# A change to a kernel

A Trainium2 kernel in raw Bass. Each change is traced through the code before it is run; then its result is given, and at the end why.

## The inputs

The reference program's inputs, by name, type and shape:

~~~text
x: float32 [4, 1024, 256]
ctx_1024: float32 [4, 77, 256]
mask_BxS2_bf1: bool [4, 77]
g_xattn: float32 [1]
g_ffn: float32 [1]
L0_xattn_wq_w: float32 [256, 256]
L0_xattn_wq_b: float32 [256]
L0_xattn_wk_w: float32 [256, 256]
L0_xattn_wk_b: float32 [256]
L0_xattn_wv_w: float32 [256, 256]
L0_xattn_wv_b: float32 [256]
L0_xattn_wo_w: float32 [256, 256]
L0_xattn_wo_b: float32 [256]
L0_ffn_wf: float32 [256, 256]
L0_ffn_uf: float32 [256, 256]
L0_ffn_bf: float32 [256]
L0_ffn_wi: float32 [256, 256]
L0_ffn_ui: float32 [256, 256]
L0_ffn_bi: float32 [256]
L0_ffn_wc: float32 [256, 256]
L0_ffn_uc: float32 [256, 256]
L0_ffn_bc: float32 [256]
L0_ffn_wo: float32 [256, 256]
L0_ffn_uo: float32 [256, 256]
L0_ffn_bo: float32 [256]
L0_ffn_in_c: float32 [256]
~~~

## The kernel

This version passes the check below. Parts that the changes do not touch are left out, as marked.

~~~python
from contextlib import ExitStack
import concourse.bass as bass
from concourse import mybir
ALU = mybir.AluOpType
ACT = mybir.ActivationFunctionType
AX = mybir.AxisListType
F32 = mybir.dt.float32
F32R = mybir.dt.float32r
BF16 = mybir.dt.bfloat16
U8 = mybir.dt.uint8
P = 128
B, N, D, H, DH, NK, TOPK = 4, 1024, 256, 16, 16, 77, 64
KD = D // P
T = B * N // P
IT = T // 2
IB = N // (2 * P)
HK = H * NK
DROP = NK - TOPK
HB = 6
KW = 10
KEY_COLS = ((0, 4), (4, KW))
# ... lines 22 to 24 left out
HC = P // DH
KC = (HK + P - 1) // P
VW = 3 * (DH + 1)
BIG = 2.0 ** 126
EPS = 1e-5
def chunk_heads(c):
    first = c * P // NK
    return first, (min((c + 1) * P, HK) - 1) // NK - first + 1
def rows(c):
    return min(P, HK - c * P)
def at_least(eng, sem, n, most=None):
    if isinstance(n, int):
        if most is not None:
            n = min(n, most)
        if n <= 0:
            return
    eng.wait_ge(sem, n)
def hold(eng, held, sem, n, most=None):
    if isinstance(n, int):
        at_least(eng, sem, n, most)
        return
    eng.wait_ge(sem, n)
# ... lines 47 to 50 left out
            slot(i, u)
def own_banks(k):
    return isinstance(k, int) and k == IT - 2
def slot_is(i, n):
# ... lines 55 to 60 stand in the diff
    return not isinstance(t, int) or 0 <= t < n
FIRST, LAST = 0, IT + 1
LN1_GROUPS = ((0, 2), (2, 4), (4, 8)) + tuple((s, s + 1) for s in range(8, T))
AHEAD = 8
WARM = 9
FIRST_PIECES = ((2, 12, H), (0, 0, HB), (1, HB, 2 * HB))
# ... lines 67 to 69 left out
def build(nc, x, ctxT, mask, w_attn, w_ffn, cols, brows, gates, out):
    x_rows = x.rearrange("b n d -> (b n) d")
    out_rows = out.rearrange("b n d -> (b n) d")
    with ExitStack() as stack:
# ... lines 74 to 77 left out
        def sem(name):
            return stack.enter_context(nc.semaphore(name))
        xres = sb("xres", [P, T, D])
        hpre = sb("hpre", [P, IT, 2, D])
        state = sb("state", [P, KD, N])
        state_h = sb("state_h", [P, 3, KD, 2 * P], F32R)
        state_l = sb("state_l", [P, 3, KD, 2 * P], F32R)
        kbd = sb("kbd", [P, B, KW, NK])
        vbd = sb("vbd", [P, B, KC, VW])
        wa = sb("wa", [P, 2, KD, D])
        wfh, wfl = sb("wfh", [P, 8, KD, D], F32R), sb("wfl", [P, 8, KD, D], F32R)
        col = sb("col", [P, 7, KD])
# ... lines 90 to 92 left out
        gcol = sb("gcol", [P, 2])
        tg = sb("tg", [P, 2])
        tgbo = sb("tgbo", [P, D])
        ident = sb("ident", [P, P])
        mbias = sb("mbias", [P, B, NK], BF16)
        first_row = sb("first_row", [P, P], BF16)
        anyk = sb("anyk", [P, B])
        escale = sb("escale", [P, B])
# ... lines 101 to 103 left out
        warm = sb("warm", [P, 4 * P], BF16)
# ... lines 105 to 110 left out
        kept = sb("kept", [P, 2, H, NK])
        negmin = sb("negmin", [P, 2, H])
        top1 = sb("top1", [P, H, 8])
        top2 = sb("top2", [P, H, 8])
        probT = sb("probT", [P, 2, KC, P])
        rden = sb("rden", [P, H])
        ctxs = sb("ctxs", [P, H * (DH + 1)])
# ... lines 118 to 126 left out
        sel = stage[0:NK, o:o + HK]
        o += HK
        hmask = stage[:, o:o + KC * H].rearrange("p (c h) -> p c h", h=H)
        o += KC * H
        cmask = stage[:, o:o + HC]
        o += HC
        kmask = stage[:, o:o + KW]
        o += KW
        ctx_in = stage[:, o:o + KD * B * NK].rearrange("p (k n) -> p k n", k=KD)
        o += KD * B * NK
        wkv = stage[:, o:o + 2 * KD * D].rearrange("p (a k d) -> p a k d", a=2, k=KD)
        o += 2 * KD * D
        mask8 = stage[:, o:o + B * NK // 4].bitcast(U8).rearrange("p (b n) -> p b n", b=B)
        keysT = probT[:, 0, 0:5, :].rearrange("p c n -> p (c n)")[:, 0:KD * B * NK]
        keysT = keysT.rearrange("p (m b n) -> p m b n", m=KD, b=B)
        vals = probT[0:NK, 1, 0:8, :].rearrange("p c n -> p (c n)").rearrange("p (b d) -> p b d", b=B)
        ustate = neg[:].rearrange("p u h n -> p (u h n)")[:, 0:IB * 2 * D]
        ustate = ustate.rearrange("p (j u d) -> p j u d", j=IB, u=2)
        s_ps = ps("s_ps", [P, 3, 512])
        pt_ps = [ps(f"pt_ps{n}", [P, 512]) for n in range(2)]
        c_ps = ps("c_ps", [P, 512])
        o_ps = ps("o_ps", [P, 512])
        g_ps = ps("g_ps", [P, 512])
# ... lines 150 to 156 stand in the diff
        pool_set, dve_set, act_set = sem("pool_set"), sem("dve_set"), sem("act_set")
        keys_ps, keys_sb, kbd_set = sem("keys_ps"), sem("keys_sb"), sem("kbd_set")
        vals_ps, vals_sb = sem("vals_ps"), sem("vals_sb")
        vrow_ps, vrow_sb = sem("vrow_ps"), sem("vrow_sb")
        ln1_stat, ln1_var, ln1_eps, rstd1 = sem("ln1_stat"), sem("ln1_var"), sem("ln1_eps"), sem("rstd1")
        ln2_stat, ln2_var, ln2_eps, rstd2 = sem("ln2_stat"), sem("ln2_var"), sem("ln2_eps"), sem("rstd2")
        rs1_in, rs2_in, last_parts = sem("rs1_in"), sem("rs2_in"), sem("last_parts")
        last_h_in, last_l_in = sem("last_h_in"), sem("last_l_in")
        xhat_in, xT_ps, xT_in = sem("xhat_in"), sem("xT_ps"), sem("xT_in")
        q_ps, q_in = sem("q_ps"), sem("q_in")
        score_ps, raw_in, neg_in = sem("score_ps"), sem("raw_in"), sem("neg_in")
        min_in, top1_in, left_in, top2_in, top2_cut, kept_in = (
            sem("min_in"), sem("top1_in"), sem("left_in"), sem("top2_in"), sem("top2_cut"), sem("kept_in"))
        mag_in = sem("mag_in")
        probT_ps, probT_in, ctx_ps, ctxs_in, rden_in, ctxn_in = (
            sem("probT_ps"), sem("probT_in"), sem("ctx_ps"), sem("ctxs_in"), sem("rden_in"), sem("ctxn_in"))
        ctxT_ps, ctxT_in, attn_ps, attn_in, biased, x2_in = (
            sem("ctxT_ps"), sem("ctxT_in"), sem("attn_ps"), sem("attn_in"), sem("biased"), sem("x2_in"))
        yhat_in, yT_ps, yT_in, yTl_in = sem("yhat_in"), sem("yT_ps"), sem("yT_in"), sem("yTl_in")
        f_in, i_in = sem("f_in"), sem("i_in")
        wfh_in, wfl_in, state_h_in, state_l_in = (
            sem("wfh_in"), sem("wfl_in"), sem("state_h_in"), sem("state_l_in"))
        gate_ps, gate_done, old_part, input_part, state_in = (
            sem("gate_ps"), sem("gate_done"), sem("old_part"), sem("input_part"), sem("state_in"))
        u_ps, u_in, sum_in, last_sum_in, h_in, fin_in, stored = (
            sem("u_ps"), sem("u_in"), sem("sum_in"), sem("last_sum_in"), sem("h_in"), sem("fin_in"),
            sem("stored"))
# ... lines 184 to 192 left out
        def load(eng, i):
            at_least(eng, x_in[i % 4], 16 * (i // 4))
            eng.dma_start(xres[:, 2 * i:2 * i + 2, :],
                          x_rows[2 * P * i:2 * P * (i + 1), :].rearrange("(u p) d -> p u d", p=P)
                          ).then_inc(x_in[i % 4], 16)
# ... lines 198 to 211 stand in the diff
            sp.dma_start(wf, w_ffn.rearrange("a (k p) n -> p a k n", p=P)).then_inc(ffn_come, 16)
            for at, n, first in HEAD_RUNS:
                for h in range(at, at + n, 2):
                    row, k = h % HC * DH, h // HC
                    sp.dma_start(wa[row:row + 2 * DH, 1, k, :],
                                 w_attn[3, (first + h - at) * DH:(first + h - at + 2) * DH, :]).then_inc(wo_come, 16)
            for i in range(4, IT):
                load(sp, i)
            with sp.Fori(0, IB) as j:
                for b in range(B):
                    hold(sp, held, fin_in, B * j + b + 1)
                    sp.dma_start(out_rows[bass.ds(2 * P * (IB * b + j), 2 * P), :]
                                 .rearrange("(u p) d -> p u d", p=P),
                                 xres[:, bass.ds(2 * (IB * b + j), 2), :]).then_inc(stored, 16)
            sp.wait_ge(stored, 16 * IT)
        @block.gpsimd
        def _(pool):
            nc.gpsimd.memset(ident[:], 0.0).then_inc(pool_set, 1)
            nc.gpsimd.memset(cmask, 1.0).then_inc(pool_set, 1)
            nc.gpsimd.memset(hmask, 1.0).then_inc(pool_set, 1)
            nc.gpsimd.memset(minus_half[:], -0.5).then_inc(pool_set, 1)
# ... lines 233 to 237 left out
            pool.wait_ge(pool_set, 4)
            nc.gpsimd.affine_select(out=ident[:], in_=ident[:], compare_op=ALU.not_equal, fill=1.0, base=0,
                                    pattern=[[-1, P]], channel_multiplier=1).then_inc(pool_set, 1)
            nc.gpsimd.affine_select(out=cmask, in_=cmask, compare_op=ALU.is_ge, fill=0.0, base=0,
                                    pattern=[[-DH, HC]], channel_multiplier=1).then_inc(pool_set, 1)
            nc.gpsimd.affine_select(out=hmask, in_=hmask, compare_op=ALU.is_ge, fill=0.0, base=0,
                                    pattern=[[P, KC], [-NK, H]], channel_multiplier=1).then_inc(pool_set, 1)
            pool.wait_ge(pool_set, 7)
            nc.gpsimd.affine_select(out=cmask, in_=cmask, compare_op=ALU.is_ge, fill=0.0, base=DH - 1,
                                    pattern=[[DH, HC]], channel_multiplier=-1).then_inc(pool_set, 1)
            nc.gpsimd.affine_select(out=hmask, in_=hmask, compare_op=ALU.is_ge, fill=0.0, base=NK - 1,
                                    pattern=[[-P, KC], [NK, H]], channel_multiplier=-1).then_inc(pool_set, 1)
            pool.wait_ge(pool_set, 9)
            nc.gpsimd.tensor_tensor(kmask[:, 0:4], cmask[:, 0:4], cmask[:, 4:8], ALU.add).then_inc(pool_set, 1)
            nc.gpsimd.tensor_tensor(kmask[:, 4:6], cmask[:, 0:2], cmask[:, 6:8], ALU.add).then_inc(pool_set, 1)
            nc.gpsimd.tensor_copy(kmask[:, 6:KW], cmask[:, 2:6]).then_inc(pool_set, 1)
            def ones():
                for c in range(KC):
                    h0, nh = chunk_heads(c)
                    one = vbd[:, :, c, :].rearrange("p b (h d) -> p b h d", d=DH + 1)[:, :, 0:nh, DH]
                    nc.gpsimd.tensor_copy(one, hmask[:, c:c + 1, h0:h0 + nh].broadcast_to([P, B, nh])
                                          ).then_inc(pool_set, 1)
            def inverse_deviation(t, mv, ve, rs, nm, var_in, eps_in, rs_in, rstd, applied):
# ... lines 261 to 266 left out
                nc.gpsimd.tensor_scalar(nm[:], mv[:, 0:1], rs[:], -1.0, ALU.mult, ALU.mult).then_inc(rstd, 1)
# ... lines 268 to 272 left out
            def divide(s, v):
                at_least(pool, ctxT_ps, s - 1)
                pool.wait_ge(rden_in, s + 1)
                nc.gpsimd.tensor_tensor(ctxn[:, v].rearrange("p (h d) -> p h d", d=DH),
# ... lines 277 to 282 stand in the diff
                nc.gpsimd.tensor_scalar(ve1[:, lo:hi], mv1[:, lo:hi, 1], EPS, None, ALU.add).then_inc(ln1_eps, 1)
                pool.wait_ge(ln1_eps, n + 1)
                nc.gpsimd.tensor_tensor(rs1[:, lo:hi], ve1[:, lo:hi], minus_half[:].broadcast_to([P, hi - lo]),
                                        ALU.pow).then_inc(rs1_in, 1)
                pool.wait_ge(rs1_in, n + 1)
                nc.gpsimd.tensor_tensor(nm1[:, lo:hi], mv1[:, lo:hi, 0], rs1[:, lo:hi], ALU.mult).then_inc(ln1_nm, 1)
                pool.wait_ge(ln1_nm, n + 1)
                nc.gpsimd.tensor_scalar(nm1[:, lo:hi], nm1[:, lo:hi], -1.0, None, ALU.mult).then_inc(rstd1, 1)
            def add_bias(s):
                pool.wait_ge(xhat_in, s + 1)
                nc.gpsimd.tensor_tensor(xres[:, s], xres[:, s], tgbo[:], ALU.add).then_inc(biased, 1)
# ... lines 294 to 297 left out
            def slot(i, u):
# ... lines 299 to 308 left out
                if t + AHEAD - 1 in range(AHEAD, T):
                    first_deviations(ln1_group(t + AHEAD - 1))
# ... lines 311 to 318 left out
                if there(t + 1):
                    s, v = t + 1, 1 - u
                    at_least(pool, min_in, s)
                    nc.gpsimd.tensor_tensor(neg[:, v], neg[:, v],
                                            negmin[:, v].rearrange("p (h o) -> p h o", o=1)
                                            .broadcast_to([P, H, NK]), ALU.add).then_inc(neg_in, 1)
                if there(t - 1):
# ... lines 326 to 331 stand in the diff
                hold(pool, held, gate_done, 4 * k + 2)
                nc.gpsimd.tensor_scalar(gate_in[:, 1], gate_in[:, 1], 0.5, 0.5, ALU.mult, ALU.add
                                        ).then_inc(i_in, 1)
            def new_state(k):
# ... lines 336 to 338 left out
                nc.gpsimd.tensor_tensor(gate_in[:, 1], gate_in[:, 1], gate_in[:, 2], ALU.mult
# ... lines 340 to 343 left out
                nc.gpsimd.tensor_tensor(state[:, :, bass.ds((k % IB) * 2 * P, 2 * P)],
                                        gate_in[:, 0].rearrange("p (k n) -> p k n", k=KD),
                                        gate_in[:, 1].rearrange("p (k n) -> p k n", k=KD), ALU.add
                                        ).then_inc(state_in, 1)
            def old_part_of(k):
                hold(pool, held, gate_done, 4 * (k) + 1)
                nc.gpsimd.tensor_scalar(gate_in[:, 0], gate_in[:, 0], 0.5, 0.5, ALU.mult, ALU.add
                                        ).then_inc(f_in, 1)
                hold(pool, held, f_in, k + 1)
                nc.gpsimd.tensor_tensor(gate_in[:, 0].rearrange("p (k n) -> p k n", k=KD),
                                        gate_in[:, 0].rearrange("p (k n) -> p k n", k=KD),
                                        state[:, :, bass.ds(((k) % IB) * 2 * P, 2 * P)], ALU.mult
                                        ).then_inc(old_part, 1)
            def state_low(k):
                hold(pool, held, state_h_in, k + 1)
                nc.gpsimd.tensor_tensor(state_l[:, bass.ds(k % 2, 1)].rearrange("p o k n -> p (o k) n"),
                                        state[:, :, bass.ds((k % IB) * 2 * P, 2 * P)],
# ... lines 361 to 363 left out
            def last_sums(j):
                pool.wait_ge(u_in, j + 1)
                pool.wait_ge(gate_done, 4 * (IB * (B - 1) + j + 1))
                for b in range(SHARE[j], B):
# ... lines 368 to 383 stand in the diff
            old_part_of(IT - 1)
            input_gate(IT - 1)
            for j in range(2, IB):
                last_sums(j)
        @block.vector
        def _(dve):
            def spread(s):
                dve.wait_ge(x_in[s // 2 % 4], 16 * (s // 8 + 1))
                at_least(dve, ln1_var, s - 1)
                nc.vector.bn_stats(st1[:, s % 2], xres[:, s]).then_inc(ln1_stat, 1)
# ... lines 394 to 412 stand in the diff
                for at, n, first in HEAD_RUNS:
                    done = nc.vector.tensor_tensor(
                        vals[:, b:b + 2, at * DH:(at + n) * DH],
                        setup_banks[b // 2][0:NK, 0:2 * D].rearrange("p (b d) -> p b d", b=2)
                        [:, :, first * DH:(first + n) * DH],
                        brow[0:NK, 0:1, first * DH:(first + n) * DH].broadcast_to([NK, 2, n * DH]), ALU.add)
                done.then_inc(vals_sb, 1)
            def least(n):
                a, h0, h1 = FIRST_PIECES[n]
                dve.wait_ge(raw0_in, n + 1)
                nc.vector.tensor_reduce(negmin[:, 0, h0:h1], neg[:, 0, h0:h1], AX.X, ALU.min, negate=True
                                        ).then_inc(min0_in, 1)
            def from_least(n):
                a, h0, h1 = FIRST_PIECES[n]
                dve.wait_ge(min0_in, n + 1)
                return nc.vector.tensor_tensor(neg[:, 0, h0:h1], neg[:, 0, h0:h1],
                                               negmin[:, 0, h0:h1].rearrange("p (h o) -> p h o", o=1)
                                               .broadcast_to([P, h1 - h0, NK]), ALU.add)
            nc.vector.memset(warm[:], 0.0).then_inc(warm_set, 1)
# ... lines 432 to 435 left out
            dve.wait_ge(col_come, 16)
            nc.vector.tensor_scalar(kbias[:], col[:, 1], -0.25, None, ALU.mult).then_inc(dve_set, 1)
            nc.vector.tensor_scalar(half[:], col[:], 0.5, None, ALU.mult).then_inc(dve_set, 1)
            dve.wait_ge(mask_come, 16)
            nc.vector.tensor_scalar(mbias[:], mask8, -BIG, BIG, ALU.mult, ALU.add).then_inc(dve_set, 1)
# ... lines 441 to 468 stand in the diff
                return done
            def take_out(dst, top, u, heads):
                for h in heads:
                    done = nc.vector.match_replace(dst[:, u, h], top[:, h], neg[:, u, h], -BIG)
                return done
            def slot(i, u):
# ... lines 475 to 480 left out
                if there(t):
                    largest(top1, u, range(FIRST_HEADS, H)).then_inc(top1_in, 1)
                if there(t):
                    hold(dve, held, top1_in, t + 1)
                    take_out(neg, top1, u, range(BEFORE_STATS))
# ... lines 486 to 490 left out
                if there(t):
                    take_out(neg, top1, u, range(BEFORE_STATS, BEFORE_STATS + 3))
# ... lines 493 to 495 left out
                if there(t):
                    take_out(neg, top1, u, range(BEFORE_STATS + 3, H)).then_inc(left_in, 1)
# ... lines 498 to 502 left out
                if there(t):
                    hold(dve, held, left_in, t + 1)
                    largest(top2, u, range(H)).then_inc(top2_in, 1)
                if u == 0 and slot_is(i, IT):
                    sums(0)
# ... lines 508 to 518 stand in the diff
                    variance(t + AHEAD)
# ... lines 520 to 526 stand in the diff
                dve.wait_ge(last_h_in, j + 1)
                nc.vector.tensor_tensor(state_l[:, PART[j]], state[:, :, j * 2 * P:(j + 1) * 2 * P],
                                        state_h[:, PART[j]].bitcast(F32), ALU.subtract).then_inc(last_l_in, 1)
            def sums(j):
                dve.wait_ge(u_ps, j + 1)
                dve.wait_ge(kept_in, T)
                nc.vector.tensor_tensor(ustate[:, j], state_bank(j).rearrange("p (u d) -> p u d", u=2),
                                        brow[:, 2:3].broadcast_to([P, 2, D]), ALU.add).then_inc(u_in, 1)
                dve.wait_ge(u_in, j + 1)
                dve.wait_ge(gate_done, 4 * (IB * (B - 1) + j + 1))
                for b in range(SHARE[j]):
                    nc.vector.tensor_tensor(hpre[:, IB * b + j], hpre[:, IB * b + j], ustate[:, j], ALU.add
                                            ).then_inc(sum_in, 1)
            def finish(j):
                for b in range(B):
                    k = IB * b + j
                    dve.wait_ge(h_in, B * j + b + 1)
                    nc.vector.scalar_tensor_tensor(xres[:, 2 * k:2 * k + 2], hpre[:, k], tg[:, 1:2],
                                                   xres[:, 2 * k:2 * k + 2], ALU.mult, ALU.add
# ... lines 546 to 557 left out
            nc.vector.tensor_tensor(gate_in[:, 1], gate_in[:, 1], gate_in[:, 2], ALU.mult).then_inc(input_part, 1)
            dve.wait_ge(old_part, IT)
            dve.wait_ge(input_part, IT)
            nc.vector.tensor_tensor(state[:, :, N - 2 * P:N], gate_in[:, 0].rearrange("p (k n) -> p k n", k=KD),
                                    gate_in[:, 1].rearrange("p (k n) -> p k n", k=KD), ALU.add
                                    ).then_inc(state_in, 1)
            state_low(3)
            sums(2)
            sums(3)
            finish(2)
# ... lines 568 to 574 stand in the diff
                nc.scalar.activation(keysT[:, m].rearrange("p b n -> p (b n)"), s_ps[:, m, 0:B * NK],
                                     ACT.Identity, bias=kbias[:, m:m + 1], scale=-0.25).then_inc(keys_sb, 1)
            def normalise(s):
                at_least(act, xT_ps, s - 1)
# ... lines 579 to 581 left out
            def turned(s):
                act.wait_ge(xT_ps, s + 1)
                nc.scalar.activation(xT[:, :, s % 2, :],
                                     pt_ps[s % 2][:, 0:KD * P].rearrange("p (k n) -> p k n", k=KD),
                                     ACT.Copy).then_inc(xT_in, 1)
            def queries(i):
                act.wait_ge(q_ps, i + 1)
                for m in range(KD):
                    qa = nc.scalar.activation(qT[:, m].rearrange("p u n -> p (u n)"),
                                              c_ps[:, m * 2 * P:(m + 1) * 2 * P], ACT.Identity,
                                              bias=col[:, 0, m:m + 1])
                qa.then_inc(q_in, 1)
            def values(chunks):
                act.wait_ge(pool_set, 9)
                for c in chunks:
                    h0, nh = chunk_heads(c)
                    act.wait_ge(vrow_ps, c + 1)
                    for h in range(nh):
                        done = nc.scalar.activation(
                            vbd[0:rows(c), :, c, h * (DH + 1):h * (DH + 1) + DH],
                            setup_banks[c % 2][0:rows(c), 0:B * nh * DH].rearrange("p (b h d) -> p b h d", b=B, d=DH)
                            [:, :, h], ACT.Copy, scale=hmask[0:rows(c), c, h0 + h:h0 + h + 1])
                    done.then_inc(vrow_sb, 1)
            def weights_high(ns):
                act.wait_ge(ffn_come, 16)
                for n in ns:
                    nc.scalar.activation(wfh[:, n], wf[:, n], ACT.Copy).then_inc(wfh_in, 1)
            def first_raw():
                act.wait_ge(score_ps, 1)
                for a, h0, h1 in FIRST_PIECES:
                    nc.scalar.activation(neg[:, 0, h0:h1].rearrange("p h n -> p (h n)"),
                                         s_ps[:, a, 0:(h1 - h0) * NK], ACT.Copy).then_inc(raw0_in, 1)
            def exps(i, u, groups):
                s, v, b = 2 * i + u - 1, 1 - u, i // IB if u == 1 else (i - 1) // IB
                at_least(act, ctx_ps, s - 1)
# ... lines 617 to 628 left out
            def gate(k, g):
                hold(act, held, gate_ps, 4 * k + g + 1)
                if g == 3:
                    nc.scalar.activation(hpre[:, bass.ds(k, 1)].rearrange("p o u d -> p (o u d)"), c_ps[:],
                                         ACT.Copy).then_inc(gate_done, 1)
                    return
                for m in range(KD):
                    src = gate_bank(k, g)[:, m * 2 * P:(m + 1) * 2 * P]
                    if g < 2:
                        a = nc.scalar.activation(gate_in[:, g, m * 2 * P:(m + 1) * 2 * P], src, ACT.Tanh,
                                                 bias=half[:, 2 + g, m:m + 1], scale=0.5)
                    else:
# ... lines 641 to 646 stand in the diff
                nc.scalar.activation(state_h[:, bass.ds(k % 2, 1)].rearrange("p o k n -> p (o k) n"),
                                     state[:, :, bass.ds((k % IB) * 2 * P, 2 * P)], ACT.Copy
                                     ).then_inc(state_h_in, 1)
            def tanhs(j):
                for b in range(B):
                    if b < SHARE[j]:
                        act.wait_ge(sum_in, sum(SHARE[:j]) + b + 1)
                    else:
                        act.wait_ge(last_sum_in, B * j - sum(SHARE[:j + 1]) + b + 1)
                    nc.scalar.activation(hpre[:, IB * b + j], hpre[:, IB * b + j], ACT.Tanh).then_inc(h_in, 1)
            def slot(i, u):
                t = 2 * i + u
                k = i - 2
                if there(t - 2):
# ... lines 661 to 663 left out
                    nc.scalar.activation(attn[:], o_ps[:, D:2 * D], ACT.Copy, scale=tg[:, 0:1]).then_inc(attn_in, 1)
                if there(t - 1):
                    s, v = t - 1, 1 - u
                    at_least(act, kept_in, s + 1)
                    nc.scalar.activation(kept[:, v], kept[:, v], ACT.Abs).then_inc(mag_in, 1)
                if u == 0 and there(k, IT):
                    at_least(act, gate_ps, 4 * k)
                    at_least(act, yT_ps, k + 1)
                    nc.scalar.activation(yTh[:].rearrange("p k u n -> p (k u n)"), pt_ps[0][:], ACT.Copy)
                    nc.scalar.activation(yT[:].rearrange("p k u n -> p (k u n)"), pt_ps[0][:], ACT.Copy
# ... lines 674 to 677 left out
                if u == 1 and there(t + 3):
# ... lines 679 to 681 left out
                    nc.scalar.activation(xT[:, :, 0, :],
                                         pt_ps[0][:, 0:KD * P].rearrange("p (k n) -> p k n", k=KD),
                                         ACT.Copy).then_inc(xT_in, 1)
                if there(t + 1):
                    s, v = t + 1, 1 - u
                    at_least(act, kept_in, s - 1)
                    at_least(act, score_ps, s + 1)
                    flat = neg[:, v].rearrange("p h n -> p (h n)")
                    nc.scalar.activation(flat[:, 0:2 * HB * NK].rearrange("p (a n) -> p a n", a=2),
                                         s_ps[:, 0:2, 0:HB * NK], ACT.Copy)
                    nc.scalar.activation(flat[:, 2 * HB * NK:HK], s_ps[:, 2, 0:HK - 2 * HB * NK],
                                         ACT.Copy).then_inc(raw_in, 1)
                if u == 0 and there(t + 3):
# ... lines 695 to 697 left out
                    nc.scalar.activation(xT[:, :, 1, :],
                                         pt_ps[1][:, 0:KD * P].rearrange("p (k n) -> p k n", k=KD),
                                         ACT.Copy).then_inc(xT_in, 1)
# ... lines 701 to 714 stand in the diff
                    s = t - 2
                    at_least(act, yT_ps, i - 1)
# ... lines 717 to 727 stand in the diff
                    at_least(act, state_in, IB + k)
                    gate(k, 0)
                if u == 1 and slot_is(i, IT):
                    last_high(1)
                if there(t - 1):
# ... lines 733 to 735 left out
                    nc.scalar.activation(ctxnT[:, v].rearrange("p k n -> p (k n)"), o_ps[:, 0:KD * P],
                                         ACT.Copy).then_inc(ctxT_in, 1)
                if u == 1 and there(k, IT):
                    gate(k, 2)
                if u == 0 and slot_is(i, IT):
                    at_least(act, state_in, IB + k)
                    gate(k, 0)
                if u == 0 and there(i + 1, IT):
                    at_least(act, score_ps, 2 * i + 2)
                    at_least(act, q_ps, i + 2)
                    for m in range(KD):
                        qa = nc.scalar.activation(qT[:, m].rearrange("p u n -> p (u n)"),
                                                  c_ps[:, m * 2 * P:(m + 1) * 2 * P], ACT.Identity,
                                                  bias=col[:, 0, m:m + 1])
                    qa.then_inc(q_in, 1)
# ... lines 751 to 760 stand in the diff
                    tanhs(0)
            def last_high(j):
                act.wait_ge(state_in, IT + j + 1)
# ... lines 764 to 769 left out
                nc.scalar.activation(state_h[:, PART[j]], state[:, :, j * 2 * P:(j + 1) * 2 * P], ACT.Copy
# ... lines 771 to 777 left out
            act.wait_ge(row_come, 32)
            nc.scalar.activation(tg[:], gcol[:], ACT.Tanh).then_inc(act_set, 1)
            queries(0)
            normalise(2)
# ... lines 782 to 788 stand in the diff
            nc.scalar.activation(yTh[:].rearrange("p k u n -> p (k u n)"), pt_ps[0][:], ACT.Copy
                                 ).then_inc(yT_in, 1)
            last_high(2)
            tanhs(1)
            act.wait_ge(state_in, IB + IT - 1)
# ... lines 794 to 798 left out
            for j in range(2, IB):
                tanhs(j)
        @block.tensor
        def _(pe):
            mm = nc.tensor.matmul
            def warm_up():
                pe.wait_ge(warm_set, 1)
                for n in range(WARM):
                    mm(c_ps[:], warm[:, 0:P], warm[:], start=True, stop=True)
            def keys():
                pe.wait_ge(ctx_come, 32)
                for m in range(KD):
                    for k in range(KD):
                        last = mm(s_ps[:, m, 0:B * NK], wkv[:, 0, k, m * P:(m + 1) * P], ctx_in[:, k],
                                  start=(k == 0), stop=(k == KD - 1))
                    last.then_inc(keys_ps, 1)
            def values(b0, b1):
                pe.wait_ge(wv_come, 16)
                for b in range(b0, b1):
                    for k in range(KD):
                        last = mm(setup_banks[b // 2][0:NK, b % 2 * D:(b % 2 + 1) * D],
                                  ctx_in[:, k, b * NK:(b + 1) * NK], wkv[:, 1, k, :],
                                  start=(k == 0), stop=(k == KD - 1))
# ... lines 822 to 828 stand in the diff
                    at_least(pe, vrow_sb, c - 1)
                    mm(setup_banks[c % 2][0:rows(c), 0:B * nh * DH], sel[:, c * P:c * P + rows(c)],
                       vals[:, :, h0 * DH:(h0 + nh) * DH], start=True, stop=True).then_inc(vrow_ps, 1)
            def turn_xhat(s):
                pe.wait_ge(xhat_in, s + 1)
                at_least(pe, xT_in, s - 1)
                for m in range(KD):
                    last = nc.tensor.transpose(pt_ps[s % 2][:, m * P:(m + 1) * P],
                                               xhat[:, s % 2, m * P:(m + 1) * P], ident[:])
                last.then_inc(xT_ps, 1)
            def queries(i):
                pe.wait_ge(xT_in, 2 * i + 2)
                pe.wait_ge(wq_come, 16)
                for m in range(KD):
                    for kk in range(KD):
                        last = mm(c_ps[:, m * 2 * P:(m + 1) * 2 * P], wa[:, 0, kk, m * P:(m + 1) * P],
# ... lines 845 to 847 left out
            def transposes(s, u, groups):
                for g in groups:
                    at_least(pe, probT_in, 3 * s + (g == 2))
                    for c in range(4 * g, min(4 * g + 4, KC)):
                        last = nc.tensor.transpose(pt_ps[(u + g) % 2][0:rows(c), (c % 4) * P:(c % 4 + 1) * P],
                                                   kept[:, 1 - u].rearrange("p h n -> p (h n)")
                                                   [:, c * P:c * P + rows(c)], ident[:])
# ... lines 855 to 905 left out
            def masks(i, v):
                at_least(pe, raw_in, 2 * i + 1 + v)
                for a in range(3):
                    n = min(HB, H - HB * a)
                    r = slice(ROW_TILE * a, ROW_TILE * (a + 1))
                    mm(s_ps[:, a, 0:n * NK], first_row[r],
                       mbias[r, bass.ds((i + 1) // IB, 1), :].broadcast_to([ROW_TILE, n, NK]), start=True, stop=True)
            def scores(i, v):
                at_least(pe, q_in, i + 2)
                for r0, r1, m, c, n, a, o in SCORE_TILES:
                    last = mm(s_ps[:, a, o * NK:(o + n) * NK], qT[r0:r1, m, v],
                              kbd[r0:r1, (i + 1) // IB, c:c + n, :].rearrange("p h n -> p (h n)"), start=False, stop=True,
                              skip_group_check=True)
                last.then_inc(score_ps, 1)
            def slot(i, u):
# ... lines 921 to 925 left out
                    out_state(0)
                if there(t + 3):
                    at_least(pe, probT_in, 3 * (t - 1), 3 * T)
# ... lines 929 to 935 stand in the diff
                    at_least(pe, mag_in, t)
                    if u == 0:
                        at_least(pe, yT_in, k + 1, IT)
# ... lines 939 to 958 left out
                if there(t - 1):
                    s, v = t - 1, 1 - u
                    b = i // IB if u == 1 else (i - 1) // IB
                    at_least(pe, ctxs_in, s)
# ... lines 963 to 966 left out
                    for c in range(KC):
# ... lines 968 to 970 left out
                        last = mm(c_ps[:, h0 * (DH + 1):(h0 + nh) * (DH + 1)], probT[0:rows(c), v, c],
                                  vbd[0:rows(c), bass.ds(b, 1), c, 0:nh * (DH + 1)]
                                  .rearrange("p b n -> p (b n)"),
                                  start=(c == 0), stop=(c == KC - 1), skip_group_check=True)
                    last.then_inc(ctx_ps, 1)
# ... lines 976 to 982 left out
                if u == 0 and there(i + 1, IT):
                    at_least(pe, ctxs_in, t, T)
                    at_least(pe, gate_done, 4 * k)
                    queries(i + 1)
                if there(t - 1):
                    s, v = t - 1, 1 - u
                    at_least(pe, attn_in, s)
                    at_least(pe, ctxn_in, s + 1)
                    for m in range(KD):
                        last = nc.tensor.transpose(o_ps[:, m * P:(m + 1) * P], ctxn[:, v, m * P:(m + 1) * P],
                                                   ident[:])
# ... lines 994 to 1000 left out
                if there(t - 1):
                    s, v = t - 1, 1 - u
                    at_least(pe, ctxT_in, s + 1)
                    if s == 0:
                        pe.wait_ge(wo_come, 16 * H // 2)
# ... lines 1006 to 1009 left out
                if u == 1 and there(k, IT):
                    at_least(pe, ctxs_in, t, T)
                    at_least(pe, q_in, i + 2, IT)
                    out_input()
# ... lines 1014 to 1037 stand in the diff
            pe.wait_ge(probT_in, 3 * T)
            pe.wait_ge(yT_in, last_k)
            turn_yhat(last_k)
            out_state(1)
# ... lines 1042 to 1063 left out
def kernel(**inputs):
# ... lines 1065 to 1072 left out
    cols = ["L0_xattn_wq_b", "L0_xattn_wk_b", "L0_ffn_bf", "L0_ffn_bi", "L0_ffn_bc", "L0_ffn_bo", "L0_ffn_in_c"]
# ... lines 1074 to 1091 left out
~~~

## The check

Each version is built for the chip and then run in the instruction-level simulator with its race detector on. The run must end, and the outputs must be finite and agree with the reference within bounds. A version can fail by a data race, a semaphore race, a deadlock, NaN or inf, wrong values, a read of memory that it has not written, or a refusal by the build. The simulator fills memory that was never written with NaN and refuses most reads of bytes that still belong to an earlier tile.

## Change 1, to the kernel above

~~~diff
--- before.py
+++ after.py
@@ -55,6 +55,7 @@
     return isinstance(i, int) and i == n
 FIRST_HEADS = 12
 BEFORE_STATS = 4
+BEFORE_SUMS = 4
 PART = (2, 2, 0, 1)
 SHARE = (4, 3, 1, 1)
 def there(t, n=T):
@@ -150,7 +151,7 @@
         col_come, mask_come, row_come, ctx_come, wv_come, wq_come, wo_come, ffn_come = (
             sem("col_come"), sem("mask_come"), sem("row_come"), sem("ctx_come"), sem("wv_come"), sem("wq_come"),
             sem("wo_come"), sem("ffn_come"))
-        warm_set, raw0_in, min0_in = sem("warm_set"), sem("raw0_in"), sem("min0_in")
+        warm_set, raw0_in, min0_in, kbd0_set = sem("warm_set"), sem("raw0_in"), sem("min0_in"), sem("kbd0_set")
         x_in, held = [sem(f"x_in{n}") for n in range(4)], sem("held")
         ln1_nm = sem("ln1_nm")
         row_set = sem("row_set")
@@ -198,14 +199,12 @@
         block = stack.enter_context(nc.Block())
         @block.sync
         def _(sp):
+            load(sp, 0)
             sp.dma_start(ctx_in, ctxT.rearrange("(k p) n -> p k n", p=P)).then_inc(ctx_come, 16)
             sp.dma_start(wkv[:, 0], w_attn[0].rearrange("(k p) n -> p k n", p=P)).then_inc(ctx_come, 16)
-            sp.dma_start(col[:], cols.rearrange("p (a k) -> p a k", k=KD)).then_inc(col_come, 16)
-            sp.dma_start(mask8, mask.rearrange("p (b n) -> p b n", b=B)).then_inc(mask_come, 16)
+            sp.dma_start(wkv[:, 1], w_attn[1].rearrange("(k p) n -> p k n", p=P)).then_inc(wv_come, 16)
             sp.dma_start(wa[:, 0], w_attn[2].rearrange("(k p) n -> p k n", p=P)).then_inc(wq_come, 16)
-            sp.dma_start(wkv[:, 1], w_attn[1].rearrange("(k p) n -> p k n", p=P)).then_inc(wv_come, 16)
             load(sp, 1)
-            sp.dma_start(gcol[:], gates).then_inc(row_come, 16)
             sp.dma_start(brow[:], brows).then_inc(row_come, 16)
             load(sp, 2)
             load(sp, 3)
@@ -277,6 +276,21 @@
                                         ctxs[:].rearrange("p (h d) -> p h d", d=DH + 1)[:, :, 0:DH],
                                         rden[:].rearrange("p (h o) -> p h o", o=1).broadcast_to([P, H, DH]),
                                         ALU.mult).then_inc(ctxn_in, 1)
+            def set_up_keys():
+                pool.wait_ge(keys_sb, KD)
+                for b in range(1, B):
+                    for m in range(KD):
+                        c0, c1 = KEY_COLS[m]
+                        nc.gpsimd.tensor_tensor(kbd[:, b, c0:c1],
+                                                keysT[:, m, b:b + 1, :].broadcast_to([P, c1 - c0, NK]),
+                                                kmask[:, c0:c1].rearrange("p (h o) -> p h o", o=1)
+                                                .broadcast_to([P, c1 - c0, NK]), ALU.mult).then_inc(kbd_set, 1)
+            def set_up_state():
+                pool.wait_ge(col_come, 16)
+                for j in range(IB):
+                    nc.gpsimd.tensor_copy(state[:, :, j * 2 * P:(j + 1) * 2 * P],
+                                          col[:, 6, :].rearrange("p (k o) -> p k o", o=1)
+                                          .broadcast_to([P, KD, 2 * P])).then_inc(state_in, 1)
             def first_deviations(n):
                 lo, hi = LN1_GROUPS[n]
                 pool.wait_ge(ln1_var, hi)
@@ -326,6 +340,8 @@
                     divide(t - 1, 1 - u)
                 if there(t + 3):
                     add_bias(t + 3)
+                if t == 0:
+                    set_up_state()
                 if u == 0 and there(i - 1, IT):
                     state_low(i - 1)
             def input_gate(k):
@@ -368,16 +384,19 @@
                     nc.gpsimd.tensor_tensor(hpre[:, IB * b + j], hpre[:, IB * b + j], ustate[:, j], ALU.add
                                             ).then_inc(last_sum_in, 1)
             first_deviations(0)
-            ones()
             first_deviations(1)
+            set_up_keys()
+            nc.gpsimd.tensor_copy(sel.rearrange("k (h n) -> k h n", h=H),
+                                  ident[0:NK, 0:NK].rearrange("p (o n) -> p o n", o=1)
+                                  .broadcast_to([NK, H, NK])).then_inc(pool_set, 1)
+            first_deviations(2)
             pool.wait_ge(row_come, 32)
             pool.wait_ge(act_set, 1)
             nc.gpsimd.tensor_scalar(tgbo[:], brow[:, 1], tg[:, 0:1], None, ALU.mult).then_inc(pool_set, 1)
-            pool.wait_ge(pool_set, 13 + KC)
-            for s in range(2):
+            pool.wait_ge(pool_set, 14)
+            for s in range(3):
                 add_bias(s)
-            first_deviations(2)
-            add_bias(2)
+            ones()
             pipeline(pool, slot, FIRST, LAST, BEGIN, END)
             new_state(IT - 2)
             last_sums(1)
@@ -394,19 +413,14 @@
             def variance(s):
                 dve.wait_ge(ln1_stat, s + 1)
                 nc.vector.bn_aggr(mv1[:, s], st1[:, s % 2]).then_inc(ln1_var, 1)
-            def set_up_keys(b):
+            def set_up_keys():
                 dve.wait_ge(pool_set, 12)
                 for m in range(KD):
                     dve.wait_ge(keys_sb, m + 1)
                     c0, c1 = KEY_COLS[m]
-                    nc.vector.tensor_tensor(kbd[:, b, c0:c1], keysT[:, m, b:b + 1, :].broadcast_to([P, c1 - c0, NK]),
+                    nc.vector.tensor_tensor(kbd[:, 0, c0:c1], keysT[:, m, 0:1, :].broadcast_to([P, c1 - c0, NK]),
                                             kmask[:, c0:c1].rearrange("p (h o) -> p h o", o=1)
-                                            .broadcast_to([P, c1 - c0, NK]), ALU.mult).then_inc(kbd_set, 1)
-            def set_up_state():
-                for j in range(IB):
-                    nc.vector.tensor_copy(state[:, :, j * 2 * P:(j + 1) * 2 * P],
-                                          col[:, 6, :].rearrange("p (k o) -> p k o", o=1)
-                                          .broadcast_to([P, KD, 2 * P])).then_inc(state_in, 1)
+                                            .broadcast_to([P, c1 - c0, NK]), ALU.mult).then_inc(kbd0_set, 1)
             def set_up_values(b):
                 dve.wait_ge(row_come, 32)
                 dve.wait_ge(vals_ps, b // 2 + 1)
@@ -441,28 +455,21 @@
             nc.vector.tensor_reduce(anyk[:], mask8, AX.X, ALU.max).then_inc(dve_set, 1)
             dve.wait_ge(dve_set, 4)
             nc.vector.tensor_scalar(escale[:], anyk[:], -1.0, None, ALU.mult).then_inc(dve_set, 1)
-            dve.wait_ge(pool_set, 9)
-            nc.vector.tensor_copy(sel.rearrange("k (h n) -> k h n", h=H),
-                                  ident[0:NK, 0:NK].rearrange("p (o n) -> p o n", o=1)
-                                  .broadcast_to([NK, H, NK])).then_inc(dve_set, 1)
-            set_up_keys(0)
             for s in range(2, 4):
                 spread(s)
                 variance(s)
-            set_up_state()
+            set_up_keys()
             set_up_values(0)
-            for b in range(1, B):
-                set_up_keys(b)
             for s in range(4, AHEAD):
                 spread(s)
                 variance(s)
+            set_up_values(2)
             least(0)
             least(1)
             from_least(0)
             least(2)
             from_least(1)
             from_least(2).then_inc(neg_in, 1)
-            set_up_values(2)
             def largest(top, u, heads):
                 for h in heads:
                     done = nc.vector.max(top[:, h], neg[:, u, h])
@@ -508,11 +515,6 @@
                 if there(t):
                     at_least(dve, top2_in, t + 1)
                     nc.vector.memset(top2[:, :, DROP - 8:8], -BIG).then_inc(top2_cut, 1)
-                if there(t - 1):
-                    at_least(dve, ctxs_in, t)
-                    at_least(dve, ctxn_in, t - 1)
-                    nc.vector.reciprocal(rden[:], ctxs[:].rearrange("p (h d) -> p h d", d=DH + 1)[:, :, DH]
-                                         ).then_inc(rden_in, 1)
                 if AHEAD <= t + AHEAD < T:
                     spread(t + AHEAD)
                 if AHEAD <= t + AHEAD < T:
@@ -520,7 +522,14 @@
                 if there(t):
                     at_least(dve, probT_ps, 3 * (t - 1))
                     hold(dve, held, top2_cut, t + 1)
-                    take_out(kept, top2, u, range(H)).then_inc(kept_in, 1)
+                    take_out(kept, top2, u, range(BEFORE_SUMS))
+                if there(t - 1):
+                    at_least(dve, ctxs_in, t)
+                    at_least(dve, ctxn_in, t - 1)
+                    nc.vector.reciprocal(rden[:], ctxs[:].rearrange("p (h d) -> p h d", d=DH + 1)[:, :, DH]
+                                         ).then_inc(rden_in, 1)
+                if there(t):
+                    take_out(kept, top2, u, range(BEFORE_SUMS, H)).then_inc(kept_in, 1)
                 if u == 1 and slot_is(i, IT):
                     finish(0)
             def state_low(j):
@@ -568,7 +577,11 @@
             finish(3)
         @block.scalar
         def _(act):
-            load(act, 0)
+            act.dma_start(col[:], cols.rearrange("p (a k) -> p a k", k=KD)).then_inc(col_come, 16)
+            act.dma_start(mask8, mask.rearrange("p (b n) -> p b n", b=B)).then_inc(mask_come, 16)
+            act.dma_start(gcol[:], gates).then_inc(row_come, 16)
+            act.wait_ge(warm_set, 1)
+            nc.scalar.activation(tg[:], warm[:, 0:2], ACT.Tanh)
             def keys(m):
                 act.wait_ge(dve_set, 1)
                 act.wait_ge(keys_ps, m + 1)
@@ -641,6 +654,11 @@
                         a = nc.scalar.activation(gate_in[:, 2, m * 2 * P:(m + 1) * 2 * P], src, ACT.Tanh,
                                                  bias=col[:, 4, m:m + 1])
                 a.then_inc(gate_done, 1)
+            def context(s):
+                if there(s):
+                    at_least(act, ctxn_in, s)
+                    at_least(act, ctx_ps, s + 1)
+                    nc.scalar.activation(ctxs[:], c_ps[:, 0:H * (DH + 1)], ACT.Copy).then_inc(ctxs_in, 1)
             def state_high(k):
                 hold(act, held, state_in, k + 1)
                 hold(act, held, gate_ps, 4 * (k - 2) + 3)
@@ -701,14 +719,17 @@
                 if t == 1:
                     act.wait_ge(dve_set, 5)
                     act.wait_ge(vrow_sb, KC)
-                    act.wait_ge(kbd_set, KD * B)
-                    act.wait_ge(pool_set, 12 + KC)
+                    act.wait_ge(kbd0_set, KD)
+                    act.wait_ge(kbd_set, KD * (B - 1))
+                    act.wait_ge(pool_set, 14 + KC)
                 if there(t - 1):
                     exps(i, u, (0,))
                 if there(t - 1):
                     exps(i, u, (1, 2))
                 if u == 1 and there(k, IT):
                     gate(k, 1)
+                if u == 1:
+                    context(t - 1)
                 if there(t + 4):
                     normalise(t + 4)
                 if there(t - 2):
@@ -717,11 +738,8 @@
                     hold(act, held, rstd2, s + 1)
                     nc.scalar.activation(yhat[:, u:u + 1], xres[:, bass.ds(s, 1), :], ACT.Identity,
                                          bias=nm2[:], scale=rs2[:]).then_inc(yhat_in, 1)
-                if there(t - 1):
-                    s = t - 1
-                    at_least(act, ctxn_in, s)
-                    at_least(act, ctx_ps, s + 1)
-                    nc.scalar.activation(ctxs[:], c_ps[:, 0:H * (DH + 1)], ACT.Copy).then_inc(ctxs_in, 1)
+                if u == 0:
+                    context(t - 1)
                 if u == 0 and there(i - 1, IT):
                     state_high(i - 1)
                 if u == 0 and there(k, IT) and not slot_is(i, IT):
@@ -751,10 +769,9 @@
                 if u == 1 and slot_is(i, IT):
                     gate(k, 3)
                 if t == 0:
-                    values(range(2, KC))
-                    weights_high(range(3))
+                    values(range(KC))
                 if t == 1:
-                    weights_high(range(3, 8))
+                    weights_high(range(8))
                 if u == 1 and slot_is(i, IT - 1):
                     last_high(0)
                 if u == 0 and slot_is(i, IT):
@@ -782,7 +799,6 @@
             normalise(3)
             first_raw()
             turned(2)
-            values(range(2))
             pipeline(act, slot, FIRST, LAST, BEGIN, END)
             act.wait_ge(gate_ps, 4 * (IT - 1))
             act.wait_ge(yT_ps, IT)
@@ -822,7 +838,7 @@
                     if b % 2:
                         last.then_inc(vals_ps, 1)
             def value_rows(chunks):
-                pe.wait_ge(dve_set, 6)
+                pe.wait_ge(pool_set, 13)
                 pe.wait_ge(vals_sb, B // 2)
                 for c in chunks:
                     h0, nh = chunk_heads(c)
@@ -929,7 +945,7 @@
                     at_least(pe, yT_in, k + u, IT)
                     turn_xhat(t + 3)
                 if u == 1 and there(t + 1):
-                    pe.wait_ge(kbd_set, KD * B)
+                    pe.wait_ge(kbd_set, KD * (B - 1))
                     masks(i, 0)
                     scores(i, 0)
                 if there(t - 1):
@@ -1014,24 +1030,22 @@
             warm_up()
             keys()
             pe.wait_ge(pool_set, 9)
+            values(0, 2)
             turn_xhat(0)
             turn_xhat(1)
-            values(0, 1)
             queries(0)
-            values(1, 2)
+            values(2, 4)
             pe.wait_ge(row_set, 4)
             pe.wait_ge(keys_sb, KD)
             pe.wait_ge(dve_set, 5)
             masks(-1, 0)
-            pe.wait_ge(kbd_set, KD)
+            pe.wait_ge(kbd0_set, KD)
             scores(-1, 0)
-            values(2, 4)
             turn_xhat(2)
             pe.wait_ge(raw0_in, 3)
             masks(-1, 1)
-            value_rows(range(2))
             slot(0, 0)
-            value_rows(range(2, KC))
+            value_rows(range(KC))
             slot(0, 1)
             pipeline(pe, slot, FIRST + 1, LAST, BEGIN, END)
             last_k = IT - 1
~~~

### Trace

1. Inventory, in diff order.
 - Constant `BEFORE_SUMS = 4`; new semaphore `kbd0_set`.
 - SP queue: `load(sp, 0)` comes first; col, mask8 and gcol leave; wv moves ahead of wq.
 - Pool gains `set_up_keys` (kbd blocks 1..3, `kbd_set`) and `set_up_state` (`state_in`, called at t == 0).
 - Pool prologue: keys, the sel copy and `first_deviations(2)` move, the tgbo wait becomes 14, `ones()` goes last.
 - DVE: `set_up_keys` writes block 0 only, on `kbd0_set`; the sel and state set-ups are removed; `set_up_values(2)` precedes `least`; the reciprocal sits inside `take_out(kept, ...)`.
 - Act: three DMAs, an early Tanh into `tg`, `context(s)`, new waits at t == 1, `values(range(KC))` at t == 0, `weights_high(range(8))` at t == 1.
 - PE: `value_rows` waits `pool_set` 13; scores waits change; the values order changes.

2. `pool_set` count. Four memsets give 4, three selects 7, two selects 9, three kmask ops 12. The sel copy is now number 13, tgbo 14, and `ones()` adds KC = (1232+127)//128 = 10, so 24. The waits are DVE 12 (kmask), PE 13 (sel), Pool 14 (tgbo), Act `14 + KC` (ones). Can tgbo stand in for sel at 13? It is issued after sel on the same engine, with `first_deviations(2)` between them, whose waits after the one for `ln1_var` are on its own later Pool instructions. Each Q7 core takes its instructions in order, so sel is finished. The counts agree.

3. `dve_set` loses sel: kbias, half, mbias, anyk, escale make 5. The printed waits are 1, 4 and 5, and PE's old 6 became `pool_set` 13. No printed wait is left above 5.

4. Pool `set_up_keys` reads kmask, written by Pool numbers 10..12. Is that read ordered without a `pool_set` wait of 12? Between them `first_deviations(0)` waits `ln1_eps` 1, raised by a Pool instruction issued after kmask. The Trainium skill's GPSIMD page says consecutive Pool instructions are no barrier between cores, while a waited completion covers all eight cores. Each core did its kmask share first, and kmask is read on the partitions that its own core wrote. sel reads ident rows 0..76 after the wait for 9. Ordered.

5. keysT lies in probT[:, 0, 0:5] and is now also read by Pool, later than before. The first write of probT[:, 0] is exps for s = 0, at t = 1, u = 1, v = 0. Just before it Act runs `act.wait_ge(kbd0_set, KD)` and `act.wait_ge(kbd_set, KD * (B - 1))`, values 2 and 6. DVE makes 2 increments and Pool 3*2 = 6. vals in probT[:, 1] is read by `value_rows`, finished through `vrow_sb` KC in the same place.

6. Readers of kbd. `scores(-1, 0)` and the v = 1 piece take block (i+1)//IB = 0, after `pe.wait_ge(kbd0_set, KD)`. `scores(0, 0)` in slot(0, 1) also takes block 0; later blocks follow `kbd_set` 6. KEY_COLS gives columns 0..3 and 4..9, all KW = 10 written. Every block has its writer first.

7. Moved DMAs. `row_come` reaches 32 only from gcol plus brow in full, and every printed wait is 32. col has `col_come`, now waited also by Pool `set_up_state`. `load(sp, 0)` still raises x_in[0]; load 4 waits 16 for it. mask8 is waited on `mask_come`. Nothing depended on their sharing SP.

8. `tg` is written twice by Act: Tanh of warm[:, 0:2] after `warm_set` 1, then Tanh of gcol. Could the first land last? Between the two Act waits `xT_ps` in `turned`, which PE raises only after waiting `xhat_in`, and Act raises that in `normalise`, issued after the unmarked first one, so the first is complete before the second.

9. Prologue cycle test. DVE: stats 0..3, `set_up_keys` (`pool_set` 12, `keys_sb`), `set_up_values(0)` (`vals_ps` 1), stats 4..7, `set_up_values(2)` (`vals_ps` 2), least.
 Pool: deviations 0 and 1 (`ln1_var` 4, given before DVE `set_up_keys`), keys, sel, deviations 2 (`ln1_var` 8), tgbo after `act_set`, three add_bias, ones.
 PE: keys, values(0, 2), xhat 0 and 1, queries(0), values(2, 4), masks, scores.
 Act: `tg`, queries(0), normalise(2) and (3), first_raw.
 `vals_ps` 1 needs only `warm_set`, ctx, wv and `pool_set` 9; `vals_ps` 2 needs xT of slots 0 and 1, from deviations 0. add_bias(2) needs normalise(2), from deviations 1. No cycle appears among the printed waits.

10. Setup banks. `value_rows` now starts at chunk 0 after slot(0, 0), waiting `vals_sb` 2, so DVE has read both banks. Chunk c waits `vrow_sb` c-1, given by Act `values(range(KC))` near the end of Act's slot 0. PE finishes slot(0, 0), whose queries(1) needs xT_in 4 from an earlier part of Act's slot 0. Act then awaits q_ps 2 and score_ps 2, both issued before `value_rows`. It drains.

11. `ones()` moved: it writes vbd column DH only, disjoint from `values`. The ctx matmul depends on probT_in, which Act gives after its wait for 24. hmask is final at 9.

12. `set_up_state` in Pool slot 0: state_in 1..4, followed by new_state on the same engine. The first reader is `state_high(0)` at t = 2 with `state_in` 1; old parts follow `gate_done`, downstream of it. Thresholds such as IB + k keep their meaning.

13. DVE reciprocal. At slot t it waits `ctxs_in` t, which needs kept(t-1), complete in the previous slot. `take_out` of the first four heads needs probT_ps 3(t-1) and top2_cut only. Divide in Pool waits `rden_in` s+1; DVE waits `ctxn_in` t-1 from the slot before. At t = T only the reciprocal runs. No loop.

14. `context` for u = 1 now precedes normalise and yhat. Does PE's ctx need either from the same slot? turn_xhat(t+3) uses xhat made in slot t-1. Where turn_yhat stands in the slot is left out; its copy to yT comes at the next u = 0. `out_input` waits `ctxs_in` t, which now arrives sooner. ctxs overwrite waits `ctxn_in` s.

15. `weights_high` all at t = 1: Pool's use of wfh is left out. Act's slot 1 needs `kept_in` 1 and rstd1 3, neither from Pool's slot 1, so a Pool wait there would still be met.

16. The counts were renumbered consistently and each moved producer has a wait. The riskiest access is Pool's late read of keysT under probT, closed by `act.wait_ge(kbd_set, KD * (B - 1))`. The remaining doubt is the earlier `context` against unseen PE lines. A pass is forecast.

Verdict before the run: it passes the check (chance of passing: 77 in 100).

### Result

The version passed the check.

## Why change 1 passed

A near version failed with a semaphore race:

~~~text
SemaphoreRace: PE (I-5733) waits for semaphore $123 kbd_set >= 2, which can be met by DVE (I-1330) (incremented it to 1), DVE (I-1332) (incremented it to 2) and also by Pool (I-228) (incremented it to 3), Pool (I-229) (incremented it to 4), Pool (I-230) (incremented it to 5), Pool (I-231) (incremented it to 6), Pool (I-232) (incremented it to 7), Pool (I-233) (incremented it to 8): on hardware the wait may pass after either.
~~~

From that version to this one:

~~~diff
--- before.py
+++ after.py
@@ -152,5 +152,5 @@
             sem("col_come"), sem("mask_come"), sem("row_come"), sem("ctx_come"), sem("wv_come"), sem("wq_come"),
             sem("wo_come"), sem("ffn_come"))
-        warm_set, raw0_in, min0_in = sem("warm_set"), sem("raw0_in"), sem("min0_in")
+        warm_set, raw0_in, min0_in, kbd0_set = sem("warm_set"), sem("raw0_in"), sem("min0_in"), sem("kbd0_set")
         x_in, held = [sem(f"x_in{n}") for n in range(4)], sem("held")
         ln1_nm = sem("ln1_nm")
@@ -421,5 +421,5 @@
                     nc.vector.tensor_tensor(kbd[:, 0, c0:c1], keysT[:, m, 0:1, :].broadcast_to([P, c1 - c0, NK]),
                                             kmask[:, c0:c1].rearrange("p (h o) -> p h o", o=1)
-                                            .broadcast_to([P, c1 - c0, NK]), ALU.mult).then_inc(kbd_set, 1)
+                                            .broadcast_to([P, c1 - c0, NK]), ALU.mult).then_inc(kbd0_set, 1)
             def set_up_values(b):
                 dve.wait_ge(row_come, 32)
@@ -720,5 +720,6 @@
                     act.wait_ge(dve_set, 5)
                     act.wait_ge(vrow_sb, KC)
-                    act.wait_ge(kbd_set, KD * B)
+                    act.wait_ge(kbd0_set, KD)
+                    act.wait_ge(kbd_set, KD * (B - 1))
                     act.wait_ge(pool_set, 14 + KC)
                 if there(t - 1):
@@ -945,5 +946,5 @@
                     turn_xhat(t + 3)
                 if u == 1 and there(t + 1):
-                    pe.wait_ge(kbd_set, KD * B)
+                    pe.wait_ge(kbd_set, KD * (B - 1))
                     masks(i, 0)
                     scores(i, 0)
@@ -1039,5 +1040,5 @@
             pe.wait_ge(dve_set, 5)
             masks(-1, 0)
-            pe.wait_ge(kbd_set, KD)
+            pe.wait_ge(kbd0_set, KD)
             scores(-1, 0)
             turn_xhat(2)
~~~

The easiest place to break is block 0 of `kbd`. The change splits its set-up across two engines: DVE writes block 0, and Pool writes blocks 1 to 3 after `pool.wait_ge(keys_sb, KD)`. Pool's last earlier dependence on DVE is `ln1_var` 4, which DVE raises before it reaches `set_up_keys`, so nothing orders DVE's two increments before Pool's six.

The near version counted all eight on `kbd_set`, and PE's `pe.wait_ge(kbd_set, KD)` asked for 2. The message names the pair: DVE (I-1330, I-1332) or Pool (I-228 to I-233) could meet that wait. PE could then run `scores(-1, 0)` on a block 0 that DVE had not finished. The rule comes from the message: a threshold must not be reachable through an increment that the wait does not count and that is ordered neither after the wait nor after the increments that it counts. In the kernel before the change DVE made all eight in program order, so 2 meant block 0.

Here DVE counts on `kbd0_set`, and `pe.wait_ge(kbd0_set, KD)` can be met only by its two writes. `kbd_set` has Pool's 3*2 = 6 alone, matched by `KD * (B - 1)`. Act waits on both before `exps` overwrites `keysT` in `probT`, so both engines have finished reading it. The simulator passed this version; a run on a chip is not run.

The trace in hindsight. The forecast was right. Steps 5 and 6 decided it: they recount 2 DVE and 6 Pool increments and match every printed wait. They never ask whether one shared semaphore would have been ambiguous, which is what the near run shows.

Step 15 is false: "needs `kept_in` 1 and `rstd1` 3, neither from Pool's slot 1" omits a need. Act's slot 1 also copies `ctxnT` from `o_ps`, which PE fills after `at_least(pe, ctxn_in, s + 1)`, value 1, raised by Pool's `divide(0, ...)` in its slot 1. That copy is printed before `weights_high(range(8))`. Step 13's "At t = T only the reciprocal runs" holds only among the pieces that it lists: `sums(0)` also runs in that DVE slot, under `if u == 0 and slot_is(i, IT):`.

Steps 9 (stats 0 and 1), 10 (the second score piece), 14 and 15 rested on left-out lines. The pass settles their deadlock doubts for the simulator.

To carry over. When part of a set-up moves to a second engine, check every threshold on its semaphore: if it can be reached through an increment that the wait does not count and that is ordered neither after the wait nor after the increments that it counts, the wait cannot tell which writes are done, so order the increments, wait for all of them or give each engine its own count.
